# A change to a kernel

A Trainium2 kernel in raw Bass. Each change is traced through the code before it is run; then its result is given, and at the end why.

## The inputs

The reference program's inputs, by name, type and shape:

~~~text
L0_attn_x: float32 [1, 2048, 128]
L0_attn_in_proj_w: float32 [772, 128]
L0_attn_conv_w: float32 [512, 4]
L0_attn_conv_b: float32 [512]
L0_attn_dt_bias: float32 [4]
L0_attn_A_log: float32 [4]
L0_attn_D: float32 [4]
L0_attn_norm_w: float32 [256]
L0_attn_out_proj_w: float32 [128, 256]
L0_attn_ln_w: float32 [128]
L0_attn_ln_b: float32 [128]
L0_ffn_wqkv: float32 [2, 128, 1536]
L0_ffn_q_scale: float32 [2, 64]
L0_ffn_k_scale: float32 [2, 64]
L0_ffn_wo: float32 [2, 512, 128]
L0_ffn_ln_g: float32 [2, 128]
L0_ffn_ln_b: float32 [2, 128]
L0_ffn_w1: float32 [2, 128, 682]
L0_ffn_b1: float32 [2, 682]
L0_ffn_w2: float32 [2, 341, 128]
L0_ffn_b2: float32 [2, 128]
L1_attn_w_down_q: float32 [64, 128]
L1_attn_w_down_kv: float32 [64, 128]
L1_attn_w_up_q: float32 [1024, 64]
L1_attn_w_up_k: float32 [1024, 64]
L1_attn_w_up_v: float32 [1024, 64]
L1_attn_w_out: float32 [128, 1024]
L1_attn_ln_scale: float32 [128]
L1_attn_ln_bias: float32 [128]
L1_ffn_input_ids: int32 [2, 64]
L1_ffn_gate_w: float32 [16, 128]
L1_ffn_gate_b: float32 [16]
L1_ffn_w13: float32 [16, 128, 128]
L1_ffn_w2: float32 [16, 128, 64]
L1_ffn_w13_s: float32 [128, 128]
L1_ffn_w2_s: float32 [128, 64]
~~~

## The kernel

This version passes the check below. Parts that the changes do not touch are left out, as marked.

~~~python
import concourse.bass as bass
from concourse import mybir
from concourse.alu_op_type import AluOpType as ALU
from contextlib import ExitStack
import numpy as np
F32 = mybir.dt.float32
F32R = mybir.dt.float32r
BF16 = mybir.dt.bfloat16
ACT = mybir.ActivationFunctionType
AX = mybir.AxisListType
P = 128
D = 128
S = 2048
T = S // P
CH = 512
NC = S // CH
# ... lines 17 to 19 left out
        self.eng, self.sem, self.n = eng, sem, 0
# ... lines 21 to 24 left out
class Space:
# ... lines 26 to 33 left out
    def sb(self, name, shape, dt=F32):
        return self.stack.enter_context(self.nc.sbuf_tensor(f"{self.name}.{name}", shape, dt))
    def ps(self, name, shape, dt=F32):
        return self.stack.enter_context(self.nc.psum_tensor(f"{self.name}_{name}", shape, dt))
    def sem(self, name):
        holder = self.nc.semaphore(f"{self.name}_{name}")
        sem = holder.__enter__()
        Space.used.append((holder, sem))
        return sem
# ... lines 43 to 45 left out
        def _(pool):
            for _, sem in Space.used:
                pool.sem_clear(sem)
# ... lines 49 to 88 left out
                def _(pool):
                    nc.gpsimd.tensor_tensor(residual[:], residual[:], shift.unsqueeze(1).broadcast_to([P, T, D]),
                                            ALU.add).then_inc(shifted, 1)
            @block.scalar
            def _(act):
                act.wait_ge(eps_ready, 1)
                act.wait_ge(var_ready, 1)
                nc.scalar.activation(spread[:], moments[:, :, 1], ACT.Sqrt,
                                     bias=eps[:, 0:1]).then_inc(std_ready, 1)
HEADS_S, HEAD_S, STATE = 4, 64, 128
INNER = HEADS_S * HEAD_S
TAPS = 4
def state_space(nc, dram, const, x_tok, out_tok):
    ident, upto, after, ones = const["ident"], const["upto"], const["after"], const["ones"]
    HP = HEADS_S * P
    with Space(nc, "ss") as sp:
# ... lines 105 to 108 left out
        rows = sp.sb("rows", [P, 3 * HEADS_S + 2 * D])
# ... lines 110 to 122 left out
        with Space(nc, "ssa") as sa:
# ... lines 124 to 133 left out
            turned = sa.ps("turned", [P, 2, CH])
            proj = sa.ps("proj", [P, 4, CH])
            zdt = sa.ps("zdt", [P, 2, CH])
            turn_done, xT_ready, pads = sa.sem("turn_done"), sa.sem("xT_ready"), sa.sem("pads")
            proj_done, raw_ready, conv_done = sa.sem("proj_done"), sa.sem("raw_ready"), sa.sem("conv_done")
            zdt_done, z_read, order = sa.sem("zdt_done"), sa.sem("z_read"), sa.sem("order")
            with nc.Block() as block:
                @block.sync
                def _(sync):
                    for dst, src in ((w_xbc, "w_xbc"), (w_zdt, "w_zdt"), (conv_w, "conv_w"), (conv_b, "conv_b"),
                                     (rows, "ss_rows"), (norm_w, "norm_w"), (w_out, "w_out_s")):
                        sync.dma_start(dst[:], dram[src]).then_inc(w_loaded, 16)
                @block.gpsimd
                def _(pool):
                    nc.gpsimd.memset(raw[:, :, 0:TAPS - 1], 0.0).then_inc(pads, 1)
                @block.tensor
                def _(pe):
                    pe.wait_ge(const["x_loaded"], 16)
                    pe.wait_ge(const["loaded"], const["count"])
                    for g in range(NC):
# ... lines 154 to 158 left out
                        ins.then_inc(turn_done, 1)
# ... lines 160 to 186 left out
                def _(act):
                    for g in range(NC):
                        act.wait_ge(turn_done, g + 1)
# ... lines 190 to 217 left out
                    nc.scalar.activation(a_exp[:], a_log, ACT.Exp).then_inc(d_a, 1)
                    act.wait_ge(d_v, 1)
                    nc.scalar.activation(e[:], size[:], ACT.Exp, scale=-1.0).then_inc(d_a, 1)
# ... lines 221 to 278 left out
        with Space(nc, "ssc") as sc:
# ... lines 280 to 289 left out
            turned = sc.ps("turned", [P, 2, CH])
# ... lines 291 to 296 left out
            m = {n: sc.sem(n) for n in names}
            h4 = "p (h q) -> p h q"
            with nc.Block() as block:
# ... lines 300 to 354 left out
                def _(act):
# ... lines 356 to 363 left out
                    for c in range(T):
# ... lines 365 to 372 left out
                        nc.scalar.activation(fade[:, c % 2], between[:, c % 2], ACT.Exp).then_inc(m["fade_ready"], 1)
# ... lines 374 to 411 left out
        with Space(nc, "ssd") as sd:
# ... lines 413 to 418 left out
            turned = sd.ps("turned", [P, 2, CH])
            PROD = 6
            prod = sd.ps("prod", [P, PROD, CH])
            m = {n: sd.sem(n) for n in ("turn_done", "yT_ready", "prod_done", "out_ready", "total_ready", "rms_ready",
                                        "order", "eps_ready", "mean_sq")}
            with nc.Block() as block:
                @block.tensor
                def _(pe):
                    def turn(t):
# ... lines 428 to 432 left out
                        ins.then_inc(m["turn_done"], 1)
                    turn(0)
                    for t in range(T):
# ... lines 436 to 443 left out
                        ins.then_inc(m["prod_done"], 1)
                @block.scalar
                def _(act):
                    for t in range(T):
                        if t == PROD:
                            act.wait_ge(m["eps_ready"], 1)
                            act.wait_ge(m["mean_sq"], 1)
                            nc.scalar.activation(rms[:], total[:], ACT.Sqrt, bias=eps[:, 0:1])\
                                .then_inc(m["total_ready"], 1)
                        act.wait_ge(m["turn_done"], t + 1)
                        if t >= 2:
                            act.wait_ge(m["prod_done"], t - 1)
                        nc.scalar.activation(yT[:, t % 2], turned[:, t % 2, 0:INNER], ACT.Copy)\
                            .then_inc(m["yT_ready"], 1)
                @block.vector
                def _(dve):
# ... lines 460 to 472 left out
                    dve.wait_ge(m["rms_ready"], 1)
                    for t in range(T):
                        dve.wait_ge(m["prod_done"], t + 1)
                        nc.vector.scalar_tensor_tensor(out=out_tok[:, t], in0=prod[:, t % PROD, 0:D],
                                                       scalar=rms[:, t:t + 1], in1=x_tok[:, t], op0=ALU.mult,
                                                       op1=ALU.add).then_inc(m["out_ready"], 1)
        normalise(nc, "ssn", out_tok, out_tok, ln_w, ln_b, x_tok)
    normalise(nc, "n0", out_tok, out_tok)
    clear_semaphores(nc)
DEPTH = 2
# ... lines 483 to 489 stand in the diff
MASKED = -1e30
def load_projection(sync, dram, tables, layer):
    sync.dma_start(tables["wqkv"][:], dram[f"wqkv{layer}"]).then_inc(tables["w_loaded"], 16)
    sync.dma_start(tables["rows"][:], dram[f"lt_rows{layer}"]).then_inc(tables["w_loaded"], 16)
def attention_layer(nc, dram, const, tables, layer, src, dst):
    with Space(nc, f"la{layer}") as sp:
        wo = sp.sb("wo", [P, PAIRS, D])
        qkT = sp.sb("qkT", [P, 2 * PAIRS, S])
        v = sp.sb("v", [P, T, INNER_L])
        inverse = sp.sb("inverse", [P, T, 2 * HEADS_L])
        project_qkv(nc, dram, const, tables, layer, src, wo, qkT, v, inverse)
        attend_local(nc, const, layer, tables["band"], qkT, v, inverse, wo, src, dst)
    feed_forward(nc, dram, const, tables, layer, dst)
def project_qkv(nc, dram, const, tables, layer, src, wo, qkT, v, inverse):
    ident, plain_turns, wqkv, rows = const["ident"], tables["turns"], tables["wqkv"], tables["rows"]
    LAG = 3
    SLOTS = LAG + 1
    QK = 2 * INNER_L
    with Space(nc, f"lp{layer}") as s:
        floored = s.sb("floored", [P, 2, 2 * HEADS_L, 2])
        turns = s.sb("turns", [P, T, 4, HEAD_L])
        hT = s.sb("hT", [P, S + 1])
        square = s.sb("square", [P, 2, QK])
        rotated = s.sb("rotated", [P, SLOTS, QK])
        crossed = s.sb("crossed", [P, 2, QK])
        turned = s.ps("turned", [P, 2, CH])
        qk_ps = s.ps("qk_ps", [P, 2, 2, CH])
        v_ps = s.ps("v_ps", [P, 2, CH])
        m = {n: s.sem(n) for n in ("turn_done", "low_ready", "high_ready", "zeroed", "qk_done", "v_done", "v_read",
# ... lines 519 to 529 left out
        with nc.Block() as block:
            @block.sync
            def _(sync):
                sync.dma_start(wo[:], dram[f"wo{layer}"]).then_inc(m["wo_loaded"], 16)
                sync.wait_ge(m["wo_loaded"], 16)
            @block.tensor
            def _(pe):
                def turn_in(g):
# ... lines 538 to 542 left out
                    ins.then_inc(m["turn_done"], 1)
# ... lines 544 to 571 left out
                pe.wait_ge(tables["w_loaded"], 32 * (layer + 1))
                pe.wait_ge(m["zeroed"], 1)
# ... lines 574 to 581 left out
            def _(act):
                def take_low(g):
                    act.wait_ge(m["turn_done"], g + 1)
                    nc.scalar.activation(hT[0:64, cols(g)], turned[0:64, g % 2], ACT.Copy).then_inc(m["low_ready"], 1)
# ... lines 586 to 617 left out
            def _(dve):
                nc.vector.memset(hT[64:P, 0:1], 0.0).then_inc(m["zeroed"], 1)
                nc.vector.memset(floored[:], NORM_MIN ** 2).then_inc(m["floor_set"], 1)
                def take_high(g):
                    dve.wait_ge(m["turn_done"], g + 1)
                    nc.vector.tensor_copy(hT[64:P, g * CH + 1:(g + 1) * CH + 1], turned[64:P, g % 2])\
                        .then_inc(m["high_ready"], 1)
                def cosines(t):
                    dve.wait_ge(m["square_ready"], t + 1)
                    dve.wait_ge(m["turns_ready"], t // 4 + 1)
                    if t >= SLOTS:
                        dve.wait_ge(m["pairs_done"], t - SLOTS + 1)
                    nc.vector.tensor_tensor(by_head(rotated[:, t % SLOTS]), heads_of(t), angles(t, 0, 0, HEAD_L),
                                            ALU.mult).then_inc(m["cos_done"], 1)
                def sines(t, k):
                    half = HEAD_L // 2
                    own, other = slice(k * half, (k + 1) * half), slice((1 - k) * half, (2 - k) * half)
                    if k == 0 and t >= 2:
                        dve.wait_ge(m["added"], t - 1)
# ... lines 637 to 664 left out
            def _(pool):
                pool.wait_ge(tables["loaded"], tables["count"])
                pool.wait_ge(tables["w_loaded"], 32 * (layer + 1))
                by_angle = rows[:].rearrange("p (a d) -> p a d", d=HEAD_L).unsqueeze(1).broadcast_to([P, 4, 4, HEAD_L])
                for g in range(NC):
                    tiles = slice(4 * g, 4 * g + 4)
                    nc.gpsimd.tensor_tensor(turns[:, tiles], plain_turns[:, tiles], by_angle, ALU.mult)\
                        .then_inc(m["turns_ready"], 1)
                def add(t):
                    pool.wait_ge(m["cos_done"], t + 1)
                    pool.wait_ge(m["sin_done"], t + 1)
                    both = rotated[:, t % SLOTS]
                    nc.gpsimd.tensor_tensor(both, both, crossed[:, t % 2], ALU.add).then_inc(m["added"], 1)
                def scale_keys(t):
                    pool.wait_ge(m["inverse_ready"], t + 1)
                    pool.wait_ge(m["added"], t + 1)
                    keys = by_head(rotated[:, t % SLOTS])[:, 1]
                    nc.gpsimd.tensor_tensor(keys, keys, inverse[:, t, HEADS_L:].unsqueeze(2)
                                            .broadcast_to([P, HEADS_L, HEAD_L]), ALU.mult).then_inc(m["scaled"], 1)
                for t in range(T + 1):
                    if t < T:
                        add(t)
                    if t:
                        scale_keys(t - 1)
def attend_local(nc, const, layer, band, qkT, v, inverse, wo, src, dst):
# ... lines 690 to 761 stand in the diff
                    if t >= 1:
                        pe.wait_ge(m["added"], t)
                    for k in range(PAIRS):
                        ins = nc.tensor.matmul(prod[:, 0:D], qkT[:, k, t * P:(t + 1) * P], wo[:, k], start=(k == 0),
                                               stop=(k == PAIRS - 1))
                    ins.then_inc(m["prod_done"], 1)
                front(0)
                front(1)
                for u in range(U + 3):
                    if u + 2 < U:
                        front(u + 2)
                    if 2 <= u < U + 2:
                        values(u - 2)
                    if u >= 4 and u % 2 == 0:
                        output((u - 4) // 2)
                    if u < U:
# ... lines 778 to 796 stand in the diff
                    for b in range(2):
# ... lines 798 to 805 stand in the diff
                    ins.then_inc(m["exp_done"], 1)
                exps(0)
                for u in range(U + 2):
                    if u + 1 < U:
                        exps(u + 1)
                    if u >= 2:
                        t, half = divmod(u - 2, 2)
                        act.wait_ge(m["o_done"], u - 1)
                        nc.scalar.activation(qkT[:, 2 * half:2 * half + 2, t * P:(t + 1) * P],
                                             oT_ps[:, 0:2 * P].rearrange("p (k n) -> p k n", k=2), ACT.Copy)\
                            .then_inc(m["oT_ready"], 1)
            @block.vector
            def _(dve):
# ... lines 819 to 826 stand in the diff
                    nc.vector.scalar_tensor_tensor(out=bias[:, u % 2].rearrange("p (b k) -> p b k", b=2),
                                                   in0=most[:, u % 2].rearrange("p (b k) -> p b k", b=2), scalar=-1.0,
                                                   in1=inverse[:, t, half * HH:(half + 1) * HH]
                                                   .rearrange("p (k b) -> p b k", b=2),
                                                   op0=ALU.mult, op1=ALU.mult).then_inc(m["bias_ready"], 1)
                def invert(u):
                    dve.wait_ge(m["exp_done"], u + 1)
                    nc.vector.reciprocal(total[:, u % SLOTS], total[:, u % SLOTS]).then_inc(m["recip_ready"], 1)
                def take_turned(u):
# ... lines 836 to 843 stand in the diff
                for u in range(U + 3):
                    if u + 2 < U:
                        biases(u + 2)
                    if u + 1 < U:
                        invert(u + 1)
                    if u < U:
                        take_turned(u)
                    if u >= 4 and u % 2 == 0:
                        t = (u - 4) // 2
                        dve.wait_ge(m["prod_done"], t + 1)
                        nc.vector.tensor_tensor(dst[:, t], prod[:, 0:D], src[:, t], ALU.add).then_inc(m["added"], 1)
def feed_forward(nc, dram, const, tables, layer, x):
    ident, moved = const["ident"], tables["moved"]
    HALF = D // 2
    GROUP = 4 * HALF
    with Space(nc, f"ff{layer}") as sp:
# ... lines 860 to 873 left out
        loaded = sp.sem("loaded")
        with Space(nc, f"fp{layer}") as s:
            turned = s.ps("turned", [P, 2, CH])
# ... lines 877 to 879 left out
            m = {n: s.sem(n) for n in ("turn_done", "hT_ready", "a_done", "g_done", "gelu_ready", "hidden_ready",
# ... lines 881 to 883 left out
            def shifted(g, lo=0):
                bank = (prod, a_ps)[g // 2][:, g % 2]
                return bank[:, lo * HALF:GROUP].rearrange("p (t d) -> p t d", d=HALF)
            with nc.Block() as block:
                @block.sync
                def _(sync):
                    for d, n in ((norm, "ffn_norm"), (w1, "w1"), (b1, "b1"), (w2, "w2"), (b2, "b2")):
                        sync.dma_start(d[:], dram[f"{n}{layer}"]).then_inc(loaded, 16)
                    if layer + 1 < DEPTH:
                        load_projection(sync, dram, tables, layer + 1)
                @block.gpsimd
                def _(pool):
                    for g in range(NC):
                        tiles = slice(4 * g, 4 * g + 4)
                        nc.gpsimd.tensor_copy(h[:, tiles, 0:HALF], x[:, tiles, 0:HALF]).then_inc(m["half_ready"], 1)
                    pool.wait_ge(loaded, 5 * 16)
                    pool.wait_ge(m["shift_done"], NC)
                    pool.wait_ge(m["half_ready"], NC)
                    pool.wait_ge(m["h_ready"], NC)
                    for g in range(NC):
                        tiles = slice(4 * g, 4 * g + 4)
                        nc.gpsimd.tensor_tensor(x[:, tiles], x[:, tiles], b2[:].unsqueeze(1).broadcast_to([P, 4, D]),
                                                ALU.add).then_inc(m["biased"], 1)
                @block.tensor
                def _(pe):
                    def shift(g):
                        first = 1 if g == 0 else 0
# ... lines 911 to 913 left out
                    def turn(g):
# ... lines 915 to 919 left out
                        ins.then_inc(m["turn_done"], 1)
# ... lines 921 to 930 left out
                    def down(t):
                        pe.wait_ge(m["hidden_ready"], HID_T * (t // 4 + 1))
                        if t >= 2:
                            pe.wait_ge(m["added"], t - 1)
# ... lines 935 to 937 left out
                        ins.then_inc(m["prod_done"], 1)
# ... lines 939 to 978 left out
                def _(dve):
# ... lines 980 to 990 left out
                    def centre(g):
                        tiles = slice(4 * g, 4 * g + 4)
                        dve.wait_ge(m["std_ready"], g + 1)
                        nc.vector.reciprocal(spread[:, tiles], spread[:, tiles]).then_inc(m["recip_ready"], 1)
                        dve.wait_ge(m["recip_ready"], g + 1)
# ... lines 996 to 1000 left out
                    def take_turned(g):
                        dve.wait_ge(m["turn_done"], g + 1)
# ... lines 1003 to 1011 left out
                    def add(t):
                        dve.wait_ge(m["prod_done"], t + 1)
                        dve.wait_ge(m["biased"], t // 4 + 1)
                        nc.vector.tensor_tensor(x[:, t], x[:, t], prod[:, t % 2, 0:D], ALU.add).then_inc(m["added"], 1)
# ... lines 1016 to 1025 left out
                    centre(3)
                    hide(2)
                    take_turned(2)
                    for c in range(1, NC):
                        for f in range(HID_T):
                            hide(c * HID_T + f)
                        if c == 1:
                            take_turned(3)
                        for t in range(4 * (c - 1), 4 * c):
                            add(t)
                    for t in range(T - 4, T):
# ... lines 1037 to 1048 stand in the diff
                def _(sync):
                    load_projection(sync, dram, tables, 0)
                    sync.dma_start(band32[:], dram["band"]).then_inc(got, 16)
                    sync.dma_start(tables["turns"][:], dram["turns"]).then_inc(tables["loaded"], 16)
                @block.gpsimd
                def _(pool):
                    nc.gpsimd.memset(tables["moved"][:, 0:1], 0.0)
                    nc.gpsimd.memset(tables["moved"][:, P + 1:], 0.0)
                    nc.gpsimd.tensor_copy(tables["moved"][:, 1:P + 1], const["ident"][:])
                @block.vector
                def _(dve):
                    dve.wait_ge(got, 16)
                    nc.vector.tensor_copy(tables["band"][:], band32[:])
        for layer in range(DEPTH):
            attention_layer(nc, dram, const, tables, layer, x if layer == 0 else cur, cur)
# ... lines 1064 to 1066 left out
            def _(dve):
                nc.vector.tensor_tensor(x[:], x[:], cur[:], ALU.add)
    normalise(nc, "n1", x, x)
HEADS_G, HEAD_G, LATENT = 16, 64, 64
# ... lines 1071 to 1079 left out
def latent_attention(nc, dram, const, x, acc):
    ident = const["ident"]
# ... lines 1082 to 1084 left out
    with Space(nc, "g") as sp:
# ... lines 1086 to 1088 left out
        waves_loaded = sp.sem("waves_loaded")
        normalise(nc, "gn", x, acc)
        with Space(nc, "ga") as s:
# ... lines 1092 to 1096 left out
            turned = s.ps("turned", [P, 2, CH])
# ... lines 1098 to 1100 left out
            m = {n: s.sem(n) for n in ("loaded", "turn_done", "hT_ready", "down_done", "c_ready", "v_done", "m_done",
                                       "doubled", "copied")}
            with nc.Block() as block:
                @block.sync
                def _(sync):
                    for d, n in ((norm, "g_norm"), (w_down, "w_down"), (w_v, "w_v"), (w_o, "w_o")):
                        sync.dma_start(d[:], dram[n]).then_inc(m["loaded"], 16)
                    sync.dma_start(waves[:], dram["g_waves"]).then_inc(waves_loaded, 16)
                @block.tensor
                def _(pe):
                    for g in range(NC):
# ... lines 1112 to 1115 left out
                        ins.then_inc(m["turn_done"], 1)
# ... lines 1117 to 1127 left out
                    for k in range(2):
                        if k:
                            pe.wait_ge(m["copied"], 2)
                        for h in range(8 * k, 8 * k + 8):
                            rows = slice(h % 2 * 64, h % 2 * 64 + 64)
                            at = h // 2 % 4
# ... lines 1134 to 1138 left out
                def _(dve):
                    dve.wait_ge(m["loaded"], 4 * 16)
                    for g in range(NC):
                        dve.wait_ge(m["turn_done"], g + 1)
                        nc.vector.tensor_scalar(hT[:, g * CH:(g + 1) * CH], turned[:, g % 2], norm[:, 0:1],
                                                norm[:, 1:2], ALU.mult, ALU.add).then_inc(m["hT_ready"], 1)
                    dve.wait_ge(m["turn_done"], NC)
# ... lines 1146 to 1162 left out
                def _(pool):
                    nc.gpsimd.memset(mixers[:, 0:2], 0.0)
# ... lines 1165 to 1169 left out
        probs = sp.sb("probs", [P, 2, S])
# ... lines 1171 to 1182 left out
        turned = sp.ps("turned", [P, CH])
        mix_ps = sp.ps("mix_ps", [P, CH])
        side = sp.ps("side", [P, 2, CH])
        m = {n: sp.sem("m_" + n) for n in
# ... lines 1187 to 1196 left out
        def projected(out, turn, kind, swap, cols):
            rows = (slice(64, P), slice(0, 64))[kind]
            return nc.tensor.matmul(out, w_up[rows, turn, swap * P:(swap + 1) * P], c[rows, cols], start=True, stop=True)
        def send_keys(sync, turn, at, half):
            sync.wait_ge(m["low_ready"], PIECES + 2 * half + 1)
            cols = slice(at * QH, (at + 1) * QH)
            for head in range(2):
                for part in range(2):
                    sync.dma_start(keys[part * 64:(part + 1) * 64, turn, head, cols].bitcast(F32),
                                   k_part[head * 64:(head + 1) * 64, part].bitcast(F32)).then_inc(m["k_loaded"], 16)
        def send_q(sync, head, chunk):
            for half in range(2):
                sync.dma_start(q_unit[half * 64:(half + 1) * 64, head].bitcast(F32),
                               q_pair[head * 64:(head + 1) * 64, :, chunk * QW:(chunk + 1) * QW].bitcast(F32))\
                    .then_inc(q_loaded[head], 16)
# ... lines 1212 to 1217 left out
        with nc.Block() as block:
            @block.sync
            def _(sync):
# ... lines 1221 to 1226 left out
                sync.wait_ge(m["zeroed"], 1)
# ... lines 1228 to 1247 left out
            def _(pool):
                nc.gpsimd.memset(near[:], 0.0).then_inc(m["zeroed"], 1)
                for n in range(PIECES):
                    pool.wait_ge(m["first_free"], 2 * n + 2)
                    nc.gpsimd.tensor_tensor(cos_part[:, n % 2], cos_part[:, n % 2], sin_part[:, n % 2], ALU.add)\
                        .then_inc(m["roped"], 1)
                nc.gpsimd.memset(zero[:], 0.0)
                nc.gpsimd.memset(mixed[:], 0.0)
                nc.gpsimd.memset(sums[:], 1.0)
                nc.gpsimd.memset(recip[:], 1.0)
            @block.tensor
            def _(pe):
                pe.wait_ge(w_loaded[0], 16)
                for n in range(PIECES):
                    kind, c_ = n % 2, n // 2
                    for swap in range(2):
                        use = 2 * n + swap
                        if use >= 4:
                            pe.wait_ge(m["first_free"], use - 3)
                        projected(score[:, use % 4], 0, kind, swap, slice(c_ * CH, (c_ + 1) * CH))\
                            .then_inc(m["first_full"], 1)
# ... lines 1269 to 1295 left out
            def _(act):
                for n in range(PIECES):
                    kind, c_ = n % 2, n // 2
                    act.wait_ge(m["roped"], n + 1)
                    if kind == 0 and c_:
                        act.wait_ge(m["k_loaded"], 64 * c_)
                    nc.scalar.activation(first_part(n, 0), cos_part[:, n % 2], ACT.Copy)\
                        .then_inc(m["high_ready"], 1)
# ... lines 1304 to 1315 left out
        def take_piece(act, half, kind):
            act.wait_ge(m["raw_free"], 2 * half + 1 + kind)
            act.wait_ge(m["piece_full"], 2 * half + 1 + kind)
            nc.scalar.activation(raw[:, kind], side[:, kind], ACT.Copy).then_inc(m["piece_taken"], 1)
        def turn_tiles(pe, r, tiles):
            for k, t in enumerate(tiles):
                ins = nc.tensor.transpose(turned[:, k * P:(k + 1) * P], probs[:, r % 2, t * P:(t + 1) * P], ident[:])
            ins.then_inc(m["turn_done"], 1)
# ... lines 1324 to 1326 left out
        def row_max(dve, slot, before):
            for k in range(4):
                dve.wait_ge(m["score_done"], 4 * before + k + 1)
                nc.vector.tensor_reduce(most[:, slot, k:k + 1], score[:, k], AX.X, ALU.max, negate=True)\
                    .then_inc(m["maxes"], 1)
            dve.wait_ge(m["maxes"], 4 * before + 4)
            nc.vector.tensor_reduce(bias[:, slot:slot + 1], most[:, slot], AX.X, ALU.min).then_inc(m["bias_ready"], 1)
        def exps(act, slot, w, r, count):
            act.wait_ge(m["bias_ready"], count)
            for k in range(2):
                nc.scalar.activation(probs[:, slot, k * 2 * CH:(k + 1) * 2 * CH],
                                     score[:, 2 * k:2 * k + 2].rearrange("p b n -> p (b n)"), ACT.Exp,
                                     bias=bias[:, slot:slot + 1],
                                     accum_out=sums[:, w, r, k:k + 1]).then_inc(m["exp_done"], 1)
        def mix(pe, w, tiles):
            for t in tiles:
                half = slice(t % 2 * 64, t % 2 * 64 + 64)
# ... lines 1344 to 1360 left out
        def take_output(act, U):
            act.wait_ge(m["out_full"], U + 1)
            act.wait_ge(m["added"], U + 1)
            nc.scalar.activation(scaled[:], side[:, 0], ACT.Copy).then_inc(m["out_taken"], 1)
        def add_output(pool, w, chunk, U):
            a = acc[:, 4 * chunk:4 * chunk + 4].rearrange("p t d -> p (t d)")
            pool.wait_ge(m["out_taken"], U + 1)
            pool.wait_ge(m["recip_ready"], U + 1)
# ... lines 1369 to 1372 left out
            pool.wait_ge(m["added"], U + 1)
            nc.gpsimd.tensor_tensor(a, a, scaled[:], ALU.add).then_inc(m["added"], 1)
        def reciprocals(dve, w, U):
            dve.wait_ge(m["added"], U + 2)
# ... lines 1377 to 1416 left out
        with nc.Block() as block:
# ... lines 1418 to 1450 left out
            def _(pool):
                pool.sem_inc(m["added"], 1)
                pool.sem_inc(m["raw_free"], 2)
                with pool.Fori(0, PAIRS_G // 2) as i:
                    for turn in range(2):
                        g = 2 * i + turn
                        for j in range(NC):
                            H = 8 * g + 2 * j
                            add_output(pool, 1, (j + 2) % NC, H)
                            make_parts(pool, g, j, 2 * j, H, 0)
                            make_parts(pool, g, j, 2 * j, H, 1)
                            make_parts(pool, g, j, 2 * j + 1, H + 1, 0)
                            add_output(pool, 0, (j + 3) % NC, H + 1)
                            make_parts(pool, g, j, 2 * j + 1, H + 1, 1)
                add_output(pool, 1, 2, UNITS)
                add_output(pool, 0, 3, UNITS + 1)
                add_output(pool, 1, 3, UNITS + 2)
                pool.wait_ge(m["added"], UNITS + 4)
            @block.tensor
            def _(pe):
# ... lines 1471 to 1474 left out
                with pe.Fori(0, PAIRS_G // 2) as i:
                    for turn in range(2):
                        g = 2 * i + turn
                        for j in range(NC):
                            for w in range(2):
                                U = 8 * g + 2 * j + w
                                for r in range(RT):
                                    G = 4 * U + r
                                    head, on = w, turn
                                    if r < RT - 1:
                                        q = q_unit[:, w, :, (r + 1) * P:(r + 2) * P]
                                    else:
                                        head = 1 - w
# ... lines 1488 to 1499 left out
                                    if r == 0:
                                        pe.wait_ge(m["piece_taken"], 2 * (8 * g + 2 * j) + (4 if w else 1))
                                        pe.wait_ge(m["mixed_ready"], U + 1)
                                        slot = 2 * (2 * i + turn + (j + 2 + w) // NC) + 1 - w
# ... lines 1504 to 1534 left out
            def _(dve):
                dve.sem_inc(m["recip_ready"], 2)
                dve.sem_inc(m["blocks_turned"], 1)
                row_max(dve, 0, 0)
                with dve.Fori(0, PAIRS_G // 2) as i:
                    for turn in range(2):
                        g = 2 * i + turn
                        for j in range(NC):
                            for w in range(2):
                                U = 8 * g + 2 * j + w
                                for r in range(RT):
                                    G = 4 * U + r
                                    if r == 3:
                                        reciprocals(dve, 1 - w, U)
                                    row_max(dve, (r + 1) % 2, G + 1)
                                    turn_blocks(dve, r, G)
                reciprocals(dve, 1, UNITS)
            @block.scalar
            def _(act):
# ... lines 1554 to 1557 left out
                with act.Fori(0, PAIRS_G // 2) as i:
                    for turn in range(2):
                        g = 2 * i + turn
                        for j in range(NC):
                            for w in range(2):
                                U = 8 * g + 2 * j + w
                                H = 8 * g + 2 * j
                                for r in range(RT):
# ... lines 1566 to 1574 left out
                                    else:
# ... lines 1576 to 1578 left out
                                        act.wait_ge(m["recip_ready"], U + 3)
                                    act.wait_ge(m["turn_done"], 2 * G + 1)
# ... lines 1581 to 1585 left out
                                    act.wait_ge(m["turn_done"], 2 * G + 2)
# ... lines 1587 to 1597 left out
def experts(nc, dram, const, x):
    ident = const["ident"]
    E = EXPERTS
    with Space(nc, "e") as sp:
# ... lines 1602 to 1608 left out
        w_loaded = sp.sem("w_loaded")
        with Space(nc, "ea") as s:
            router = s.sb("router", [P, E])
            rows = s.sb("rows", [P, E])
# ... lines 1613 to 1622 left out
            turned = s.ps("turned", [P, 2, CH])
            score_ps = s.ps("score_ps", [P, CH])
            comb_ps = s.ps("comb_ps", [P, 4, CH])
            m = {n: s.sem(n) for n in ("loaded", "turn_done", "xT_ready", "score_done", "score_ready", "zeroed",
                                       "comb_ready", "comb_done", "order", "combT_ready", "high_ready")}
            with nc.Block() as block:
                @block.sync
                def _(sync):
                    for d, n in ((router, "router"), (rows, "router_bias"), (lower, "lower"), (copy32, "head_copy")):
                        sync.dma_start(d[:], dram[n]).then_inc(m["loaded"], 16)
                    for d, n in ((w_gate, "w_gate"), (w_up, "w_up_e"), (w_down, "w_down_e")):
                        sync.dma_start(d[:], dram[n]).then_inc(w_loaded, 16)
                @block.tensor
                def _(pe):
                    for g in range(NC):
                        if g >= 2:
                            pe.wait_ge(m["xT_ready"], g - 1)
                        for k in range(4):
                            ins = nc.tensor.transpose(turned[:, g % 2, k * P:(k + 1) * P], x[:, 4 * g + k], ident[:])
                        ins.then_inc(m["turn_done"], 1)
                    pe.wait_ge(m["loaded"], 4 * 16)
                    pe.wait_ge(m["xT_ready"], NC)
                    for t in range(T):
                        ins = nc.tensor.matmul(score_ps[:, t * E:(t + 1) * E], xT[:, t * P:(t + 1) * P], router[:],
                                               start=True, stop=True)
                    ins.then_inc(m["score_done"], 1)
                    pe.wait_ge(m["comb_ready"], 1)
                    for t in range(T):
                        ins = nc.tensor.transpose(comb_ps[0:64, t // 4, (t % 4) * P:(t % 4 + 1) * P], comb[:, t],
                                                  ident[:])
                    ins.then_inc(m["comb_done"], 1)
                @block.scalar
                def _(act):
                    for g in range(NC):
                        act.wait_ge(m["turn_done"], g + 1)
                        nc.scalar.activation(xT[:, g * CH:(g + 1) * CH], turned[:, g % 2], ACT.Copy)\
                            .then_inc(m["xT_ready"], 1)
                    act.wait_ge(m["score_done"], 1)
                    nc.scalar.activation(score[:].rearrange("p t e -> p (t e)"), score_ps[:, 0:T * E], ACT.Sigmoid)\
                        .then_inc(m["score_ready"], 1)
                @block.gpsimd
                def _(pool):
                    nc.gpsimd.memset(comb[:], 0.0).then_inc(m["zeroed"], 1)
                @block.vector
                def _(dve):
# ... lines 1668 to 1688 left out
                    dve.wait_ge(m["zeroed"], 1)
# ... lines 1690 to 1699 left out
        with Space(nc, "eb") as s:
# ... lines 1701 to 1706 left out
            m = {n: s.sem(n) for n in ("g_done", "u_done", "silu_ready", "mult_done", "hidden_ready", "prod_done",
                                       "added")}
            with nc.Block() as block:
                @block.tensor
                def _(pe):
# ... lines 1712 to 1723 left out
                    def down(t):
                        pe.wait_ge(m["hidden_ready"], GROUPS * (t // 4 + 1))
                        if t >= 2:
                            pe.wait_ge(m["added"], t - 1)
# ... lines 1728 to 1730 left out
                        ins.then_inc(m["prod_done"], 1)
# ... lines 1732 to 1738 left out
                def _(act):
                    for n in range(NC * GROUPS):
                        act.wait_ge(m["g_done"], n + 1)
                        if n >= 2:
                            act.wait_ge(m["mult_done"], n - 1)
                        nc.scalar.activation(gated[:, n % 2], g_ps[:, n % 2], ACT.Silu).then_inc(m["silu_ready"], 1)
                @block.vector
                def _(dve):
# ... lines 1747 to 1762 left out
                    def add(t):
                        dve.wait_ge(m["prod_done"], t + 1)
                        nc.vector.tensor_tensor(x[:, t], x[:, t], prod[:, t % 2, 0:D], ALU.add).then_inc(m["added"], 1)
# ... lines 1766 to 1773 left out
def build(nc, dram, out, stages=4):
    with Space(nc, "top") as top:
        x_tok = top.sb("x_tok", [P, T, D])
        const = {n: top.sb(n, [P, P]) for n in ("ident", "upto", "after", "ones")}
        const["ident16"] = top.sb("ident16", [P, P], BF16)
        const["x_loaded"], const["loaded"] = nc.alloc_semaphore("x_loaded"), nc.alloc_semaphore("consts_loaded")
# ... lines 1780 to 1782 left out
        with nc.Block() as block:
            @block.sync
            def _(sync):
                sync.dma_start(x_tok[:], dram["x"].rearrange("(t p) d -> p t d", p=P)).then_inc(const["x_loaded"], 16)
                for n in ("ident", "upto", "after"):
                    sync.dma_start(const[n][:], dram[n]).then_inc(const["loaded"], 16)
            @block.vector
            def _(dve):
                nc.vector.memset(const["ones"][:], 1.0)
                dve.wait_ge(const["loaded"], const["count"])
                nc.vector.tensor_copy(const["ident16"][:], const["ident"][:])
# ... lines 1794 to 1805 left out
                def _(sync):
                    sync.dma_start(out.rearrange("(t p) d -> p t d", p=P), last[:]).then_inc(stored, 16)
                    sync.wait_ge(stored, 16)
def _layout(i):
    f = {k: np.asarray(v) for k, v in i.items()}
    a = {}
    def rows(*vs):
        return np.ascontiguousarray(np.broadcast_to(np.concatenate([v.reshape(-1) for v in vs])[None],
                                                    (P, sum(v.size for v in vs))))
    k = np.arange(P)
    a["ident"] = np.eye(P, dtype=np.float32)
    a["upto"] = (k[:, None] <= k[None]).astype(np.float32)
    a["after"] = (k[:, None] > k[None]).astype(np.float32)
# ... lines 1819 to 1821 left out
    a["w_zdt"] = np.concatenate([w[:INNER], w[3 * INNER:]]).T
    a["conv_w"] = f["L0_attn_conv_w"].reshape(4, P, TAPS).transpose(1, 0, 2)
    a["conv_b"] = f["L0_attn_conv_b"].reshape(4, P).T
    a["ss_rows"] = rows(f["L0_attn_dt_bias"], f["L0_attn_A_log"], f["L0_attn_D"], f["L0_attn_ln_w"], f["L0_attn_ln_b"])
    a["norm_w"] = f["L0_attn_norm_w"].reshape(2, P).T
    a["w_out_s"] = f["L0_attn_out_proj_w"].T.reshape(2, P, D).transpose(1, 0, 2)
    half = np.arange(0, HEAD_L, 2, dtype=np.float32)
    freqs = np.arange(S, dtype=np.float32)[:, None] * (1.0 / 10000.0 ** (half / HEAD_L)).astype(np.float32)[None]
    base = (half + 0.4 * HEAD_L) / (1.4 * HEAD_L)
    power = (np.arange(S, dtype=np.float32) - S // 2) / (WINDOW // 2)
    scale = base[None].astype(np.float64) ** power[:, None]
    cos, sin = np.cos(freqs.astype(np.float64)), np.sin(freqs.astype(np.float64))
# ... lines 1834 to 1842 stand in the diff
            for r in (0, 32):
                head_copy[r + 2 * g + h, g, h * 64:(h + 1) * 64] = 1.0
    a["head_copy"] = head_copy
    swap = np.r_[HEAD_L // 2:HEAD_L, 0:HEAD_L // 2]
    for n in range(DEPTH):
        a[f"wqkv{n}"] = f["L0_ffn_wqkv"][n]
        q, k = f["L0_ffn_q_scale"][n], f["L0_ffn_k_scale"][n]
        a[f"lt_rows{n}"] = rows(q, q[swap], k, k[swap])
        a[f"wo{n}"] = f["L0_ffn_wo"][n].reshape(PAIRS, P, D).transpose(1, 0, 2)
        pad = HID_T * P - HIDDEN
        a[f"w1{n}"] = np.pad(f["L0_ffn_w1"][n].reshape(D, 2, HIDDEN), ((0, 0), (0, 0), (0, pad)))
        a[f"b1{n}"] = np.pad(f["L0_ffn_b1"][n].reshape(2, HIDDEN), ((0, 0), (0, pad)))\
            .reshape(2, HID_T, P).transpose(2, 0, 1)
        a[f"w2{n}"] = np.pad(f["L0_ffn_w2"][n], ((0, pad), (0, 0))).reshape(HID_T, P, D).transpose(1, 0, 2)
        a[f"b2{n}"] = rows(f["L0_ffn_b2"][n])
        a[f"ffn_norm{n}"] = np.stack([f["L0_ffn_ln_g"][n], f["L0_ffn_ln_b"][n]], 1)
    a["g_norm"] = np.stack([f["L1_attn_ln_scale"], f["L1_attn_ln_bias"]], 1)
    a["w_down"] = np.concatenate([f["L1_attn_w_down_q"], f["L1_attn_w_down_kv"]]).T
    a["w_v"] = f["L1_attn_w_up_v"].reshape(PAIRS_G, P, LATENT).transpose(1, 0, 2)
    a["w_o"] = f["L1_attn_w_out"].T.reshape(PAIRS_G, P, D).transpose(1, 0, 2)
    order = np.r_[0:HEAD_G:2, 1:HEAD_G:2]
    turned = np.r_[1:HEAD_G:2, 0:HEAD_G:2]
    ups = []
    for name in ("L1_attn_w_up_q", "L1_attn_w_up_k"):
        w = f[name].reshape(PAIRS_G, 2, HEAD_G, LATENT)
        for o in (order, turned):
# ... lines 1869 to 1900 left out
~~~

## The check

Each version is built for the chip and then run in the instruction-level simulator with its race detector on. The run must end, and the outputs must be finite and agree with the reference within bounds. A version can fail by a data race, a semaphore race, a deadlock, NaN or inf, wrong values, a read of memory that it has not written, or a refusal by the build. The simulator fills memory that was never written with NaN and refuses most reads of bytes that still belong to an earlier tile. The race detector takes semaphore waits and drains, with what follows from them, as order. Queue order serves between TensorE's matmuls and transposes, except in the row-tile case below; on another engine it does not order a compute instruction's write after an earlier compute instruction's read, whatever the distance. It also counts as data races, when nothing orders them, two engines on one PSUM bank and 32-partition quadrant, reads included; two matmuls from different row tiles of one tiling mode into one bank and quadrant; and two Pool instructions in which different Q7 cores both read or both write the same 16 partitions, the cores being counted from each operand's start partition. A wait on an engine's compute instruction covers its earlier compute instructions. Most reads of SBUF or PSUM bytes last written under another tensor's name are refused, padding included.

## Change 1, to the kernel above

~~~diff
--- before.py
+++ after.py
@@ -483,7 +483,7 @@
 HEADS_L, HEAD_L, WINDOW = 8, 64, 64
 INNER_L = HEADS_L * HEAD_L
 PAIRS = HEADS_L // 2
-KEYS = WINDOW + P
+KEYS = 2 * WINDOW
 HIDDEN = 341
 HID_T = 3
 NORM_MIN = 1e-12
@@ -690,72 +690,77 @@
     ident = const["ident"]
     HH = HEADS_L // 2
     U = 2 * T
-    W = 2 * P
     SLOTS = 3
     with Space(nc, f"lt{layer}") as s:
-        probs = s.sb("probs", [P, SLOTS, HH, W])
-        before = s.sb("before", [P, 2, HH * P])
-        own = s.sb("own", [P, 2, HH * P])
+        probs = s.sb("probs", [P, SLOTS, HH, KEYS])
+        across = s.sb("across", [P, 2, HH * P])
+        v_late = s.sb("v_late", [P, T, INNER_L])
         most = s.sb("most", [P, 2, HH])
         bias = s.sb("bias", [P, 2, HH])
         total = s.sb("total", [P, SLOTS, HH])
         sim = s.ps("sim", [P, 2, 2, CH])
-        own_ps = s.ps("own_ps", [P, CH])
-        before_ps = s.ps("before_ps", [P, CH])
+        turned = s.ps("turned", [P, 2, CH])
         oT_ps = s.ps("oT_ps", [P, CH])
         prod = s.ps("prod", [P, CH])
-        names = ["zeroed", "sim_done", "max_ready", "bias_ready", "exp_done", "recip_ready", "probs_ready",
-                 "turn_done", "own_ready", "before_ready", "o_done", "oT_ready", "prod_done", "added"]
+        names = ["v_zeroed", "sim_done", "max_ready", "bias_ready", "exp_done", "recip_ready", "probs_ready",
+                 "turn_done", "across_ready", "o_done", "oT_ready", "prod_done", "added"]
         m = {n: s.sem(n) for n in names}
-        def first_key(u):
-            return WINDOW if u < 2 else 0
+        late = ((0, 1), (1, 4), (4, 8), (8, 12), (12, T))
+        v_moved = [s.sem(f"v_moved{k}") for k in range(len(late))]
         with nc.Block() as block:
+            @block.sync
+            def _(sync):
+                for k, (lo, hi) in enumerate(late):
+                    if lo:
+                        sync.dma_start(v_late[0:64, lo:hi], v[64:P, lo - 1:hi - 1]).then_inc(v_moved[k], 16)
+                    sync.dma_start(v_late[64:P, lo:hi], v[0:64, lo:hi]).then_inc(v_moved[k], 16)
             @block.tensor
             def _(pe):
                 def front(u):
                     t, half = divmod(u, 2)
-                    lo = first_key(u)
                     if u >= 2:
                         pe.wait_ge(m["exp_done"], u - 1)
                     for b in range(2):
-                        nc.tensor.matmul(sim[:, u % 2, b, 0:2 * KEYS], const["ident16"][:], band[:], start=True,
+                        nc.tensor.matmul(sim[:, u % 2, b, 0:2 * KEYS], const["ident16"][:],
+                                         band[:, int(t == 0) * 2 * KEYS:(int(t == 0) + 1) * 2 * KEYS], start=True,
                                          stop=False)
                     for k in range(2):
                         pair = 2 * half + k
-                        for b in range(2):
-                            bank = sim[:, u % 2, b]
-                            rows = slice(b * 64, b * 64 + 64)
-                            ins = nc.tensor.matmul(bank[:, k * KEYS + lo:(k + 1) * KEYS],
-                                                   qkT[rows, pair, t * P:(t + 1) * P],
-                                                   qkT[rows, PAIRS + pair, t * P - WINDOW + lo:(t + 1) * P],
-                                                   start=False, stop=(k == 1))
+                        for q in range(2):
+                            lo = WINDOW if t == 0 and q == 0 else 0
+                            at = t * P + q * WINDOW
+                            for b in range(2):
+                                rows = slice(b * 64, b * 64 + 64)
+                                ins = nc.tensor.matmul(sim[q * 64:q * 64 + 64, u % 2, b, k * KEYS + lo:(k + 1) * KEYS],
+                                                       qkT[rows, pair, at:at + WINDOW],
+                                                       qkT[rows, PAIRS + pair, at - WINDOW + lo:at + WINDOW],
+                                                       start=False, stop=(k == 1))
                     ins.then_inc(m["sim_done"], 1)
                 def turn(u):
                     pe.wait_ge(m["probs_ready"], u + 1)
-                    if u >= 1:
-                        pe.wait_ge(m["own_ready"], u)
-                        pe.wait_ge(m["before_ready"], u)
+                    if u >= 2:
+                        pe.wait_ge(m["across_ready"], u - 1)
                     for h in range(HH):
-                        nc.tensor.transpose(before_ps[:, h * P:(h + 1) * P], probs[:, u % SLOTS, h, 0:P], ident[:])
-                        ins = nc.tensor.transpose(own_ps[:, h * P:(h + 1) * P], probs[:, u % SLOTS, h, P:], ident[:])
+                        ins = nc.tensor.transpose(turned[:, u % 2, h * P:(h + 1) * P], probs[:, u % SLOTS, h], ident[:])
                     ins.then_inc(m["turn_done"], 1)
                 def values(u):
                     t, half = divmod(u, 2)
-                    pe.wait_ge(m["own_ready"], u + 1)
-                    pe.wait_ge(m["before_ready"], u + 1)
+                    pe.wait_ge(m["across_ready"], u + 1)
+                    for k, (lo, hi) in enumerate(late):
+                        if u == 2 * lo:
+                            pe.wait_ge(v_moved[k], 32 if lo else 16)
+                    if u == 0:
+                        pe.wait_ge(m["v_zeroed"], 1)
                     if u >= 1:
                         pe.wait_ge(m["oT_ready"], u)
                     for k in range(2):
-                        for b in range(2):
-                            slot = slice((2 * b + k) * P, (2 * b + k + 1) * P)
-                            head = half * HH + 2 * k + b
-                            channels = slice(head * HEAD_L, (head + 1) * HEAD_L)
-                            out = oT_ps[b * 64:b * 64 + 64, k * P:(k + 1) * P]
-                            ins = nc.tensor.matmul(out, v[:, t, channels], own[:, u % 2, slot], start=True,
-                                                   stop=(t == 0))
-                            if t:
-                                ins = nc.tensor.matmul(out, v[:, t - 1, channels], before[:, u % 2, slot],
-                                                       start=False, stop=True)
+                        for q, known in enumerate((v_late, v)):
+                            for b in range(2):
+                                at = (2 * b + k) * P + q * WINDOW
+                                head = half * HH + 2 * k + b
+                                ins = nc.tensor.matmul(oT_ps[b * 64:b * 64 + 64, k * P + q * WINDOW:k * P + (q + 1) * WINDOW],
+                                                       known[:, t, head * HEAD_L:(head + 1) * HEAD_L],
+                                                       across[:, u % 2, at:at + WINDOW], start=True, stop=True)
                     ins.then_inc(m["o_done"], 1)
                 def output(t):
                     pe.wait_ge(m["oT_ready"], 2 * t + 2)
@@ -778,19 +783,17 @@
                         turn(u)
             @block.gpsimd
             def _(pool):
-                nc.gpsimd.memset(probs[:, :, :, 0:P], 0.0).then_inc(m["zeroed"], 1)
+                nc.gpsimd.memset(v_late[0:64, 0], 0.0).then_inc(m["v_zeroed"], 1)
                 for u in range(U):
                     slot = u % SLOTS
                     pool.wait_ge(m["recip_ready"], u + 1)
-                    p = probs[:, slot, :, WINDOW:]
+                    p = probs[:, slot]
                     nc.gpsimd.tensor_tensor(p, p, total[:, slot].unsqueeze(2).broadcast_to([P, HH, KEYS]),
                                             ALU.mult).then_inc(m["probs_ready"], 1)
             @block.scalar
             def _(act):
-                act.wait_ge(m["zeroed"], 1)
                 def exps(u):
                     t, half = divmod(u, 2)
-                    lo = first_key(u)
                     act.wait_ge(m["bias_ready"], u + 1)
                     if u >= SLOTS:
                         act.wait_ge(m["turn_done"], u - SLOTS + 1)
@@ -798,8 +801,8 @@
                         for k in range(2):
                             slot = 2 * b + k
                             head = half * HH + 2 * k + b
-                            ins = nc.scalar.activation(probs[:, u % SLOTS, slot, WINDOW + lo:],
-                                                       sim[:, u % 2, b, k * KEYS + lo:(k + 1) * KEYS], ACT.Exp,
+                            ins = nc.scalar.activation(probs[:, u % SLOTS, slot],
+                                                       sim[:, u % 2, b, k * KEYS:(k + 1) * KEYS], ACT.Exp,
                                                        scale=inverse[:, t, head:head + 1],
                                                        bias=bias[:, u % 2, slot:slot + 1],
                                                        accum_out=total[:, u % SLOTS, slot:slot + 1])
@@ -819,8 +822,7 @@
                 def biases(u):
                     dve.wait_ge(m["sim_done"], u + 1)
                     t, half = divmod(u, 2)
-                    lo = first_key(u)
-                    scores = sim[:, u % 2, :, 0:2 * KEYS].rearrange("p b (k n) -> p b k n", k=2)[:, :, :, lo:]
+                    scores = sim[:, u % 2, :, 0:2 * KEYS].rearrange("p b (k n) -> p b k n", k=2)
                     nc.vector.tensor_reduce(most[:, u % 2].rearrange("p (b k) -> p b k", b=2), scores, AX.X,
                                             ALU.max).then_inc(m["max_ready"], 1)
                     dve.wait_ge(m["max_ready"], u + 1)
@@ -836,8 +838,7 @@
                     dve.wait_ge(m["turn_done"], u + 1)
                     if u >= 2:
                         dve.wait_ge(m["o_done"], u - 1)
-                    nc.vector.tensor_copy(before[:, u % 2], before_ps[:]).then_inc(m["before_ready"], 1)
-                    nc.vector.tensor_copy(own[:, u % 2], own_ps[:]).then_inc(m["own_ready"], 1)
+                    nc.vector.tensor_copy(across[:, u % 2], turned[:, u % 2]).then_inc(m["across_ready"], 1)
                 biases(0)
                 biases(1)
                 invert(0)
@@ -1037,12 +1038,12 @@
                         add(t)
 def local_transformer(nc, dram, const, x, cur):
     with Space(nc, "lt") as sp:
-        tables = {"turns": sp.sb("turns", [P, T, 4, HEAD_L]), "band": sp.sb("band", [P, 2 * KEYS], BF16),
+        tables = {"turns": sp.sb("turns", [P, T, 4, HEAD_L]), "band": sp.sb("band", [P, 4 * KEYS], BF16),
                   "moved": sp.sb("moved", [P, 2 * P]), "loaded": nc.alloc_semaphore("tables_loaded"), "count": 16,
                   "wqkv": sp.sb("wqkv", [P, 3 * INNER_L]), "rows": sp.sb("rows", [P, 4 * HEAD_L]),
                   "w_loaded": nc.alloc_semaphore("lt_w_loaded")}
         with Space(nc, "lc") as s:
-            band32 = s.sb("band32", [P, 2 * KEYS])
+            band32 = s.sb("band32", [P, 4 * KEYS])
             got = s.sem("got")
             with nc.Block() as block:
                 @block.sync
@@ -1834,9 +1835,10 @@
     turns = np.stack([np.concatenate([cos * scale] * 2, 1), np.concatenate([-sin * scale, sin * scale], 1),
                       np.concatenate([8 * cos / scale] * 2, 1), np.concatenate([-8 * sin / scale, 8 * sin / scale], 1)], 1)
     a["turns"] = turns.astype(np.float32).reshape(T, P, 4, HEAD_L).transpose(1, 0, 2, 3)
-    i, j = np.arange(P)[:, None], np.arange(KEYS)[None] - WINDOW
+    i, j = np.arange(P)[:, None] % WINDOW, np.arange(KEYS)[None] - WINDOW
     band = np.where((i < j) | (i > j + WINDOW), np.float32(MASKED), np.float32(0))
-    a["band"] = np.concatenate([band, band], 1)
+    first = np.where((np.arange(P)[:, None] < WINDOW) & (j < 0), np.float32(MASKED), band)
+    a["band"] = np.concatenate([band, band, first, first], 1)
     head_copy = np.zeros((64, EXPERTS // 2, P), np.float32)
     for g in range(EXPERTS // 2):
         for h in range(2):
~~~

### Trace

1. Inventory in diff order.
 - `KEYS` goes from 192 to 128.
 - SBUF: `probs` becomes [P,3,4,128], `before` and `own` become `across`, and `v_late` [P,16,512] is new.
 - PSUM: `own_ps` and `before_ps` become `turned` [P,2,CH].
 - Semaphores: `zeroed`, `own_ready` and `before_ready` go. `v_zeroed`, `across_ready` and five `v_moved` come.
 - A sync block fills `v_late` by DMA.
 - `front` splits each tile into two 64-query blocks `q` and picks a band half by `t == 0`.
 - `turn` makes one transpose per head. `values` uses `v_late` and `v`.
 - Pool zeroes `v_late[0:64, 0]` and scales all of `probs[:, slot]`.
 - ACT exps and the DVE maximum read all 128 keys. DVE makes one copy.
 - `band` and `band32` widen to 512 columns; the host table changes.

2. Mask. `i` is now the partition mod 64 and `j` runs -64..63. The old rule allowed i-64 <= j <= i. For q=1, query 64+i' and key 64+j' keep the same difference. For i'=0 the allowed keys are -64..0; for i'=63 they are -1..63. All lie within 128 columns. `first` also masks j<0 on partitions 0..63, the nonexistent keys. For t=0, q=1, keys start at token 0 and all exist, so the plain band is right there. The table is [P,512] float32; `band32` matches it, and `band` matches its shape. The slices are 0:256 for t>0 and 256:512 for t=0.

3. `front`. For u=0, q=0: `lo`=64, `at`=0, keys 0..63, output columns 64..127 and 192..255. For u=0, q=1: `at`=64, keys 0..127. For u=17 (t=8, half 1), q=1: `at`=1088, keys 1024..1151. For u=31, q=1: keys end at 2048, within `S`. Output is 64 partitions by 128 columns, matching M=64. Are all columns of `sim` written? The band matmul covers 128 partitions by 256 columns with `start=True`, setting the bits. By the Trainium skill's PSUM page a matmul without the first flag then adds. So the omitted columns at t=0 hold -1e30, not NaN.

4. Can two row tiles meet in one bank? Rows `b*64` give row tile b, and the bank is `sim[.., u%2, b, ..]`. Row tile 0 writes only bank b=0 and row tile 64 only bank b=1; the two `q` are column tiles of the same row tile. The band matmul spans all rows and is in another tiling mode. In `values`, K=128 for both sources, so the row tile is the full one and `b` only moves the output partitions. No conflict.

5. Accumulation in `oT_ps`. Each of eight matmuls is its own group with `start=True, stop=True` into disjoint 64-column pieces (bases 0, 64, 128, 192). A later start in the same quadrants clears bits, not data, and nothing later adds to the pieces. All 256 columns that ACT reads are written.

6. Values arithmetic. Transposed probabilities have key on partitions and query on columns. For q=0, key rows 0..63 are tile t-1 rows 64..127 and key rows 64..127 are tile t rows 0..63. The DMAs write `v_late[0:64, lo:hi]` from `v[64:P, lo-1:hi-1]` and `v_late[64:P, lo:hi]` from `v[0:64, lo:hi]`, exactly that. For q=1 the keys are tile t, so `v[:, t]` is right. `at = (2*b+k)*P + q*WINDOW` matches slot 2b+k written by exps, with head half*4+2k+b.

7. Who writes every byte of `v_late` first? Low half: tile 0 by the Pool memset, tiles 1..15 by groups (1,4), (4,8), (8,12), (12,16). High half: tiles 0..15 by all five groups. The memset and the DMAs are disjoint. Zero probability times an unwritten NaN would be NaN, but `v_zeroed` is waited at u=0.

8. DMA waits. Group 0 has one DMA, and the wait is 16. The others have two DMAs on one semaphore and the wait is 32, their full sum. The Trainium skill's DMA page says only the full count means landed; a total of 32 needs both. The waits fall at u=0, 2, 8, 16, 24, each before the first use of its tiles. PE passes all five, so no DMA is outstanding at the block's end. Source `v` is finished in the earlier block and not written here. Dtypes agree, so HWDGE does no cast.

9. `turned` and `across`. `turn(u)` waits `across_ready` u-1, meaning copy u-2 finished with bank u%2. `take_turned(u)` waits `turn_done` u+1 and `o_done` u-1, meaning values(u-2) finished reading `across[:, u%2]`. At u=2 the waits are 1, 3 and 1; at u=31 they are 30, 32 and 30. PE writes one bank while DVE reads the other, so no collision. `values(u)` waits `across_ready` u+1.

10. Removed `zeroed` wait. It protected the memset of `probs`, which is gone. ACT now writes all 128 columns of each head. Slot reuse at u=3 waits `turn_done` 1, which follows `probs_ready` 1, so Pool's reads of `probs` and `total` are covered. Pool operands all start at partition 0, the memset included, so core assignment does not cross.

11. Does a cycle arise? PE trip u runs front(u+2), values(u-2), output, turn(u). front(u+2) needs exps(u), which needs turn(u-3) and biases(u). values(u-2) needs take_turned(u-2). take_turned(u) needs values(u-2), earlier in the same PE trip. The sync block waits for nothing, and Pool's memset comes first. Last trips: values(31) at u=33, output(15) at u=34, within `range(U + 3)`. No cycle.

12. ACT overwrites queries of tile t in `qkT` after `o_done`. The front of another tile reads only its own queries, and keys are in pairs 4..7. Safe.

13. Space. PSUM: 4+2+1+1 = 8 banks. SBUF in this Space: 6144+4096+32768+112 = 43120 bytes. `project_qkv`, with the same outer tensors live, needs 256+16384+8196+8192+16384+8192 = 57604 bytes, so the peak is still there. That peak grows only by the band's 256 bytes. Printed tensors, with two token buffers, give about 203268 bytes against about 212,800; top-level lines are left out, but a third 8192-byte buffer would still fit.

14. Semaphores rise by four per layer, eight in all; the clear points are left out. Exhaustion of the semaphores is not shown.

15. Weighing: the riskiest new access is the PE read of `v_late`, closed by the 16 or 32 waits on `v_moved` together with `v_zeroed`. The forecast is a pass; the residue is unseen semaphore and space totals.

Verdict before the run: it passes the check (chance of passing: 88 in 100).

### Result

The version passed the check. It also gave the right result on a Trainium2 chip.

## Why change 1 passed

A near version deadlocked:

~~~text
DeadlockException: Deadlock detected!
simulate(): machine quiescent with 50 timeline(s) still parked — deadlock:
  core 0 I-2775: parked on SemWait { wait: SyncWait { sync_type: semaphore, id: 178, ant_name: Some("lt0_v_zeroed"), wait_mode: sem_ge_imm, wait_value: Some(1), wait_reg: None }, receive_overhead_ns: 29 }
  core 0 I-3680: parked on SemWait { wait: SyncWait { sync_type: semaphore, id: 183, ant_name: Some("lt0_recip_ready"), wait_mode: sem_ge_imm, wait_value: Some(5), wait_reg: None }, receive_overhead_ns: 35 }
[cut]
~~~

From that version to this one:

~~~diff
--- before.py
+++ after.py
@@ -784,4 +784,5 @@
             @block.gpsimd
             def _(pool):
+                nc.gpsimd.memset(v_late[0:64, 0], 0.0).then_inc(m["v_zeroed"], 1)
                 for u in range(U):
                     slot = u % SLOTS
~~~

The most fragile access is the first PE read of `v_late`. For tile 0 the group `(0, 1)` has `lo` 0, so the sync block sends only `v_late[64:P, lo:hi]`. No DMA writes `v_late[0:64, 0]`. Its only writer is `nc.gpsimd.memset(v_late[0:64, 0], 0.0).then_inc(m["v_zeroed"], 1)`, and `values(0)` waits for both `v_moved[0]` at 16 and `v_zeroed` at 1. The masked probabilities for those key rows are zero, but the rows must still be finite.

The near version lacks only that memset. The line is also the sole increment of `lt0_v_zeroed`, and the message shows I-2775 parked on `lt0_v_zeroed` at 1. The second parked wait follows from the code: `take_turned(2)` first waits `turn_done` 3, and `turn(2)` stands behind `values(0)` in PE's order, so it is never issued. DVE has then run `invert(0)` to `invert(3)`, so `recip_ready` stands at 4 and Pool's trip u=4 waits for 5, as I-3680 shows.

The deciding rule, from the code, is that a `wait_ge` needs an increment some engine issues. Removing both memset and wait would expose unwritten bytes to the matmul; that was not run.

The trace in hindsight. The forecast was right. Step 7 decided it: it names the Pool memset as the writer of tile 0's low half and the `v_zeroed` wait at u=0. Step 8 closes the DMA half with the full counts 16 and 32, and step 11 notes that Pool's memset comes first. The result settles the doubts of steps 13 and 14: the build found space for the left-out tensors and enough semaphores.

To carry over. When a new buffer is filled by several writers and one edge slice by a lone memset, check that this memset exists, that it carries the increment its consumer waits for, and that the other writers' waits reach their full counts.
